# A change to a kernel

A Trainium2 kernel in raw Bass. Each change is traced through the code before it is run; then its result is given, and at the end why.

## The inputs

From the reference program:

~~~python
kernel_name = 'mk_early_fusion_embed_d2_tok_img1024_r4_2883b9'
~~~

The reference program's inputs, by name, type and shape:

~~~text
x: float32 [32, 96, 96, 3]
x_txt: int32 [32, 32]
L0_tok_W_proj: float32 [256, 768]
L0_tok_b_proj: float32 [256]
L0_tok_pos_emb: float32 [36, 256]
L0_txt_weights: float32 [1026, 256]
L0_attn_ln_gamma: float32 [256]
L0_attn_ln_beta: float32 [256]
L0_attn_Wq: float32 [32, 32]
L0_attn_bq: float32 [32]
L0_attn_Wk: float32 [32, 32]
L0_attn_bk: float32 [32]
L0_attn_Wv: float32 [32, 32]
L0_attn_bv: float32 [32]
L0_attn_Wp: float32 [32, 32]
L0_attn_u_bias: float32 [8, 32]
L0_attn_v_bias: float32 [8, 32]
L0_attn_Wo: float32 [256, 256]
L0_attn_bo: float32 [256]
L0_ffn_w1: float32 [1024, 256]
L0_ffn_conv_w: float32 [1024, 1, 3]
L0_ffn_conv_b: float32 [1024]
L0_ffn_w2: float32 [256, 1024]
L1_attn_qkv_w: float32 [48, 256]
L1_attn_qkv_b: float32 [48]
L1_attn_proj_w: float32 [256, 256]
L1_attn_proj_b: float32 [256]
L1_ffn_Wr: float32 [8, 256]
L1_ffn_br: float32 [8]
L1_ffn_W1: float32 [8, 1024, 256]
L1_ffn_b1: float32 [8, 1024]
L1_ffn_W2: float32 [8, 256, 1024]
L1_ffn_b2: float32 [8, 256]
~~~

## The kernel

This version passes the check below. Parts that the changes do not touch are left out, as marked.

~~~python
import numpy as np
import concourse.bass as bass
from concourse import mybir
from contextlib import ExitStack
F32 = mybir.dt.float32
BF16 = mybir.dt.bfloat16
I32 = mybir.dt.int32
U32 = mybir.dt.uint32
ALU = mybir.AluOpType
ACT = mybir.ActivationFunctionType
AX = mybir.AxisListType
RED = bass.bass_isa.ReduceOp
P = 128
B, S_IMG, S_TXT = 32, 36, 32
S = S_IMG + S_TXT
NTOK = B * S
D = 256
C = D // P
TILES = NTOK // P
PAIRS = TILES // 2
LN_STEPS = PAIRS + 1
HALF = 6
HALVES = ((0, 2 * HALF), (2 * HALF, TILES))
PARTS = (HALVES, tuple((t, min(t + 2, TILES)) for t in range(0, TILES, 2)), HALVES, HALVES)
# ... lines 25 to 27 left out
EGN = B // EG * S_IMG
NTXT = B * S_TXT
TAB = S_TXT + 2
H, DH = 8, 32
HC = H // C
DEEP = 4
SCORE_LAG = 4
LAG = 6
# ... lines 36 to 38 left out
FJ = FF // P
GB = 4
GN = GB * S
GROUPS = B // GB
# ... lines 43 to 45 left out
MAX_TILES = (NTOK + E * (P - 1)) // P
ON_POOL = 8
EPS = 1e-5
MAGIC = 1.5 * 2.0 ** 23
PSUM_W = 512
WE = C * FF + FJ * D
# ... lines 52 to 63 stand in the diff
def wait(e, sem, v):
    if isinstance(v, int) and v <= 0:
        return
    e.wait_ge(sem, v)
def program(nc, a, out):
    ctx = ExitStack()
    with ctx:
# ... lines 71 to 99 left out
        ident = sb("ident", [P, P])
        identb = sb("identb", [P, P], BF16)
        onesf = sb("onesf", [P, P])
# ... lines 103 to 120 left out
        convw = sb("convw", [P, FJ * 3])
# ... lines 122 to 174 left out
        x1 = [r.take([2 * D]) for _ in range(2)]
# ... lines 176 to 179 left out
        qdiag = [*(r.take([P]) for _ in range(TILES - 1)), last_tile[1]]
# ... lines 181 to 201 left out
        diag = r.take([len(PE_CHUNKS), 3, P])
        fo = [r.take([C, GN]) for _ in range(2)]
        ziT = yT_t[:, 0:NTOK].bitcast(BF16).rearrange("p (c n) -> p c n", c=C)
        rsb = yT_t[:, NTOK:2 * NTOK]
# ... lines 206 to 247 left out
        zeros = Region(moe_w, RAW_SLOT * WE, (RAW_SLOT + 1) * WE).take([MAX_TILES // 3 * D])
# ... lines 249 to 259 left out
        ps = ctx.enter_context(nc.psum_tensor("ps", [P, 8, PSUM_W], F32))
# ... lines 261 to 263 left out
        (pool_past, sync_past, ld_emb, ld_txt, ld_ln, ld_at, ld_w12, ld_ff, ld_a1, ld_pj, ld_rt, ld_b2, ld_pe,
         ld_moe, ld_moe5, ld_moe467,
         consts, iotas, txt_step, posb_ok, emb_mm, emb_out, txt_mm, txt_out,
         ln_tokps, ln_tok, ln_bn, ln_ba, ln_mv, ln_ve, ln_rstd, ln_z, ln_zT, ln_out,
         q_z, q_amax, q_step, q_inv, q_scaled, q_mul, q_diag, q_bps,
         wq_abs, wq_sum, wq_mean, wq_inv, wq_a, wq_b, wq_done, pj_done) = [sem(n) for n in (
             "pool_past sync_past ld_emb ld_txt ld_ln ld_at ld_w12 ld_ff ld_a1 ld_pj ld_rt ld_b2 ld_pe "
             "ld_moe ld_moe5 ld_moe467 "
             "consts iotas txt_step posb_ok emb_mm emb_out txt_mm txt_out "
             "ln_tokps ln_tok ln_bn ln_ba ln_mv ln_ve ln_rstd ln_z ln_zT ln_out "
             "q_z q_amax q_step q_inv q_scaled q_mul q_diag q_bps "
             "wq_abs wq_sum wq_mean wq_inv wq_a wq_b wq_done pj_done").split()]
        (at_bias, at_pbps, at_pbd, at_wvops, at_wvo, at_turn, at_free, at_vps, at_v, at_posps, at_posp, at_cps, at_s,
         at_mx, at_sub, at_p, at_pTps, at_pT, at_ctxps, at_rz, at_ctx, at_res, at_ones) = [
             sem(n) for n in (
                 "at_bias at_pbps at_pbd at_wvops at_wvo at_turn at_free at_vps at_v at_posps at_posp at_cps at_s "
                 "at_mx at_sub at_p at_pTps at_pT at_ctxps at_rz at_ctx at_res at_ones").split()]
        (ff_pad, ff_diag, ff_cv, ff_mm, ff_u, ff_t1, ff_t2, ff_s, ff_av, ff_mx, ff_tps, ff_scale, ff_dgs, ff_ips, ff_sps, ff_mr, ff_mul, ff_si, ff_ops, ff_fo, ff_res) = [sem(n) for n in (
             "ff_pad ff_diag ff_cv ff_mm ff_u ff_t1 ff_t2 ff_s ff_av ff_mx ff_tps ff_scale "
# ... lines 283 to 286 left out
        (z_kept, rt_c, rt_lgps, rt_lg, rt_step, rt_cntps, rt_pos, rt_te, rt_pps, rt_cb, sc_zero, sc_rows,
         mo_b1, mo_xTps, mo_xT, mo_hps, mo_ha, mo_hb, mo_yps, mo_y,
         fin_add, fin_pool, fin_pool_out, fin_out, st_zero) = [
            sem(n) for n in (
                "z_kept rt_c rt_lgps rt_lg rt_step rt_cntps rt_pos rt_te rt_pps rt_cb sc_zero sc_rows "
                "mo_b1 mo_xTps mo_xT mo_hps mo_ha mo_hb mo_yps mo_y "
                "fin_add fin_pool fin_pool_out fin_out st_zero").split()]
# ... lines 294 to 299 left out
        fin_in = [sem(f"fin_in{i}") for i in range(GATH)]
        block = ctx.enter_context(nc.Block())
        def tokps(par):
            return ps[:, par, :]
        def zTps(par):
# ... lines 305 to 316 stand in the diff
            return g * len(DVE_CHUNKS) + sum(c <= j for c in DVE_CHUNKS)
        def batches(part, order):
            for s in range(-1, B + LAG + 1):
                for name, lag in order:
                    if name in ("first", "second", "quant", "features"):
                        part[name](s)
                    elif 0 <= s - lag < B:
                        part[name](s - lag)
        def first_of(s):
# ... lines 326 to 332 left out
            if r == 3 and g - 2 in range(PAIRS - 1):
                return [("ln", g - 2, 0)]
# ... lines 335 to 345 left out
        steps = B + LAG + 1
        for s in range(-1, steps):
            for use in (*first_of(s), *((("ctxT", s - LAG),) if 0 <= s - LAG < B else ()), *second_of(s)):
                turns[use] = len(turns)
        for u in range(PAIRS - 1, LN_STEPS):
            turns["ln", u, 0] = len(turns)
        @block.sync
        def _(sp):
# ... lines 354 to 366 left out
            for t, n in ((convw, "conv_w"), (convb, "conv_b")):
                sp.dma_start(t[:, :], a[n]).then_inc(ld_ff, 16)
# ... lines 369 to 386 left out
            batches({"back": scores_back, "out": scores_out}, [("out", 0), ("back", 1)])
            sp.wait_ge(st_zero, 1)
            for n in range(3):
                k = MAX_TILES // 3 * P
                for rows in (xs, ys):
                    sp.dma_start(rows[n * k:(n + 1) * k, :].rearrange("(p t) d -> p (t d)", p=P),
                                 zeros).then_inc(sc_zero, 16)
# ... lines 394 to 428 left out
            for lo in range(ON_POOL, TILES, 3):
                hi = min(lo + 3, TILES)
                sp.wait_ge(fin_add, hi - ON_POOL)
                sp.dma_start(out[lo * P:hi * P, :].rearrange("(t p) d -> p t d", p=P), tm[:, lo:hi]
# ... lines 433 to 437 left out
        def _(gp):
            gp.iota(gidx, [[1, NTXT]], base=0, channel_multiplier=0,
                    allow_small_or_imprecise_dtypes=True).then_inc(iotas, 1)
            gp.iota(base.rearrange("p (b s) -> p b s", b=B), [[S_TXT, B], [0, S_TXT]], base=0,
# ... lines 442 to 444 left out
            gp.memset(ident[:, :], 0.0).then_inc(consts, 1)
            gp.memset(onesf[:, :], 1.0).then_inc(consts, 1)
# ... lines 447 to 450 left out
            gp.affine_select(out=ident[:, :], in_=ident[:, :], compare_op=ALU.not_equal, fill=1.0,
# ... lines 452 to 459 left out
            gp.tensor_copy(identb[:, :], ident[:, :]).then_inc(consts, 1)
            def past(gp):
                gp.sem_inc(pool_past, 1)
            def ln_rstd_part(k, part):
                lo, hi = PARTS[k][part]
                n = part_of(k, part) + 1
                gp.wait_ge(ln_mv, n)
                if k == 0:
                    gp.tensor_scalar(ve[:, lo:hi], var[:, lo:hi], 1.0 + EPS, EPS * EPS,
                                     ALU.mult, ALU.add).then_inc(ln_ve, 1)
                else:
                    gp.tensor_scalar(ve[:, lo:hi], var[:, lo:hi], EPS, None, ALU.add).then_inc(ln_ve, 1)
                gp.wait_ge(ln_ve, n)
                gp.tensor_tensor(rstd[:, lo:hi], ve[:, lo:hi], neg_half[:, lo:hi], ALU.pow).then_inc(ln_rstd, 1)
            def ln_rstd_all(k):
                for part in range(len(PARTS[k])):
                    ln_rstd_part(k, part)
            def step_diagonal(u):
                gp.wait_ge(q_step, u + 1)
                for t in range(2 * u, 2 * u + pairs(u)):
                    ins = gp.tensor_tensor(qdiag[t], ident[:, :], qstep[:, t:t + 1].to_broadcast([P, P]), ALU.mult)
                ins.then_inc(q_diag, 1)
# ... lines 482 to 487 stand in the diff
                        gp.wait_ge(wq_abs, n + 1)
                        gp.partition_all_reduce(wsum[:, 2 + n:3 + n], w1m[:, n:n + 1], P,
                                                RED.add).then_inc(wq_sum, 1)
            def subtract_max(b):
                gp.wait_ge(at_mx, b + 1)
                gp.tensor_tensor(sx[b % 2], sx[b % 2], mx[b % 2].unsqueeze(2).to_broadcast([S, H, S]),
                                 ALU.subtract).then_inc(at_sub, 1)
            def quant_scales(s):
                u, r = (s - LAG - 5) // GB, (s - LAG - 5) % GB
                if u in range(PAIRS - 1):
                    if r == 1:
# ... lines 499 to 522 stand in the diff
                gp.tensor_tensor(dgs, ident[0:S, 0:S].unsqueeze(1).to_broadcast([S, GB, S]),
                                 tk_out.unsqueeze(2).to_broadcast([S, GB, S]), ALU.mult).then_inc(ff_dgs, 1)
            def ff_add(g):
                gp.wait_ge(ff_fo, 2 * g + 2)
                at = slice(g * GN, (g + 1) * GN)
                gp.tensor_tensor(hT[:, :, at], hT[:, :, at], fo[g % 2], ALU.add).then_inc(ff_res, 1)
# ... lines 529 to 535 left out
            gp.wait_ge(rt_lg, LN_STEPS)
# ... lines 537 to 547 left out
            gp.wait_ge(z_kept, LN_STEPS)
# ... lines 549 to 573 left out
        def _(act):
# ... lines 575 to 578 left out
            for m in range(4):
                c, half = m // 2, m % 2
                act.wait_ge(txt_mm, m + 1)
                dst = hT[:, c].rearrange("p (b s) -> p b s", s=S)[:, half * B // 2:(half + 1) * B // 2, S_IMG:S]
                act.activation(dst, ps[:, 4 + m, 0:PSUM_W].rearrange("p (b s) -> p b s", s=S_TXT),
                               ACT.Copy).then_inc(txt_out, 1)
            for c in range(C):
                act.wait_ge(at_pbps, c + 1)
                act.activation(pbd[:, c], ps[:, 4 + c, 0:HC * SP1], ACT.Copy).then_inc(at_pbd, 1)
            def evac_tok(k):
                def step(u, par, n):
                    g = through(k, u)
                    act.wait_ge(ln_tokps, g + 1)
                    act.activation(tm_t[:, u * 2 * D:(u * 2 + n) * D], tokps(par)[:, 0:n * D],
                                   ACT.Copy).then_inc(ln_tok, 1)
                for u in range(LN_STEPS):
                    step(u, u % 2, pairs(u))
            def evac_zT(k):
                def step(u, par, n):
                    g = k * LN_STEPS + u
                    act.wait_ge(ln_zT, g + 1)
                    w = n * P
                    if k == 0:
                        for c in range(C):
                            ins = act.activation(yT[:, c, u * 2 * P:u * 2 * P + w], zTps(par)[:, c * w:(c + 1) * w],
                                                 ACT.Identity, bias=beta[:, c:c + 1], scale=gamma[:, c:c + 1])
                    elif k == 2:
                        src = zTps(par)[:, 0:C * w].rearrange("p (c n) -> p c n", c=C)
                        ins = act.activation(yT[:, :, u * 2 * P:u * 2 * P + w], src, ACT.Copy)
                    else:
                        wait(act, rt_lgps, u - 1)
                        src = zTps(par)[:, 0:C * w].rearrange("p (c n) -> p c n", c=C)
                        ins = act.activation(zTs[par][:, :, 0:w], src, ACT.Copy)
                    ins.then_inc(ln_out, 1)
                    if k == 3:
                        act.activation(hT_t[:, u * 2 * D:(u * 2 + n) * D], z[par][:, 0:n * D],
                                       ACT.Copy).then_inc(z_kept, 1)
                for u in range(LN_STEPS):
                    step(u, u % 2, pairs(u))
# ... lines 618 to 620 left out
            for k in range(C):
                act.wait_ge(at_wvops, k + 1)
                act.activation(wvo[:, k], ps[:, 4 + k, 0:D], ACT.Copy).then_inc(at_wvo, 1)
# ... lines 624 to 628 left out
            def evac_v(b):
                act.wait_ge(at_vps, b + 1)
                wait(act, at_ctxps, b - 1)
                act.activation(vaug[b % 2][:, :, 0:DH], ps[0:S, 1, 0:D].rearrange("p (h d) -> p h d", h=H),
                               ACT.Copy).then_inc(at_v, 1)
            def evac_ctxT(b):
                act.wait_ge(at_turn, turns["ctxT", b] + 1)
                act.activation(ctxT[b // GB % 2][:, :, b % GB * S:(b % GB + 1) * S],
                               ps[:, 0, 0:C * S].rearrange("p (c n) -> p c n", c=C), ACT.Copy).then_inc(at_free, 1)
            def evac_pT(b):
                act.wait_ge(at_pTps, b + 1)
                wait(act, at_ctxps, b)
                act.activation(prT.rearrange("p (a h) c -> p a (h c)", a=C), ps[0:S, 6:8, 0:HC * S],
                               ACT.Copy).then_inc(at_pT, 1)
            def evac_pos(b):
                act.wait_ge(at_posps, b + 1)
                wait(act, at_out[b % SHIFTS], 16 * (b // SHIFTS))
                act.activation(posp[b % SHIFTS], ps[0:S, 2:4, 0:HC * SP1], ACT.Copy).then_inc(at_posp, 1)
# ... lines 647 to 653 left out
                        act.activation(qv[g % 2][:, c], ps[:, 0, 0:GN], ACT.Identity, bias=bqv[:, c:c + 1])
                        act.activation(qu[g % 3][:, c], ps[:, 0, 0:GN], ACT.Identity,
                                       bias=bqu[:, c:c + 1]).then_inc(at_free, 1)
            def evac_ln(uses):
                for use in uses:
                    if use[0] == "ln":
# ... lines 660 to 675 stand in the diff
                    evac_features(u)
            act.wait_ge(at_bias, 1)
            batches({"features": features, "exp": exps, "v": evac_v, "ctxT": evac_ctxT, "pT": evac_pT, "pos": evac_pos,
                     "first": lambda s: (evac_q(first_of(s)), evac_ln(first_of(s))),
# ... lines 680 to 688 stand in the diff
                act.activation(tt[j], uu[j // 2][:, j % 2, :, 1:S + 1], ACT.Identity, bias=convb[:, j:j + 1],
                               scale=convw[:, 3 * j + 1:3 * j + 2]).then_inc(ff_t1, 1)
            def silu(g, j):
                if j == 0:
                    wait(act, ff_si, g - 1)
                dst = sv[g % 2]
                if j in PE_CHUNKS:
                    act.wait_ge(ff_cv, on_pe(g, j))
                    src = ps[:, CONV_BANKS[(on_pe(g, j) - 1) % 2], 0:GN]
                    act.activation(dst[:, j], src, ACT.Silu, bias=convb[:, j:j + 1]).then_inc(ff_s, 1)
# ... lines 699 to 705 left out
                act.activation(av[k % 2], sv[g % 2][:, 2 * k:2 * k + 2], ACT.Abs).then_inc(ff_av, 1)
            def out_scale(g):
                act.wait_ge(ff_sps, g + 1)
                wait(act, ff_fo, 2 * g)
                act.activation(mrs, ps[:, SCALE_BANK, 0:GN], ACT.Copy).then_inc(ff_mr, 1)
# ... lines 711 to 724 stand in the diff
                n = 2 if u < PAIRS else 1
                act.activation(tm_t[:, u * 2 * D:(u * 2 + n) * D], tokps(u % 2)[:, 0:n * D],
                               ACT.Copy).then_inc(ln_tok, 1)
            for u in range(5):
                tok_step(u)
            out_scale(GROUPS - 1)
            for u in range(5, LN_STEPS):
# ... lines 732 to 740 left out
            def evac_o7(g, par):
                act.wait_ge(a1_ops, g + 1)
                act.activation(o7[par], ps[0:HS, 4, 0:GN], ACT.Copy).then_inc(a1_o, 1)
# ... lines 744 to 757 left out
            def evac_x(i):
                act.wait_ge(mo_xTps, i + 1)
                wait(act, mo_hps, i - 1)
                act.activation(xT[i % 2], ps[:, 6 + i % 2, 0:D], ACT.Copy).then_inc(mo_xT, 1)
# ... lines 762 to 775 left out
        def _(dve):
# ... lines 777 to 786 left out
            step(dve.scalar_tensor_tensor(sepv, tokf, 4.0, gidx, ALU.is_equal, ALU.mult))
# ... lines 788 to 790 left out
            step(dve.scalar_tensor_tensor(padv, tokf, 1.0, padv, ALU.is_equal, ALU.mult))
# ... lines 792 to 798 left out
            step(dve.scalar_tensor_tensor(runs, runs, 1.0, runp, ALU.add, ALU.mult))
# ... lines 800 to 806 left out
            for g in range(EG):
                for c in range(C):
                    m = g * C + c
                    dve.wait_ge(emb_mm, m + 1)
                    nb = B // EG
# ... lines 812 to 815 left out
            def ternary_part(b):
# ... lines 817 to 823 left out
                elif b == 2:
                    dve.wait_ge(wq_sum, 2)
                    dve.tensor_scalar(w1m[:, :], wsum[:, 2:4], 1.0 / (D * FF), EPS, ALU.mult,
# ... lines 827 to 829 left out
                elif b == 3:
                    dve.wait_ge(wq_inv, 1)
                    for n, raw in enumerate((w1raw, w2raw)):
                        dve.tensor_scalar(raw, raw, wsum[:, n:n + 1], MAGIC, ALU.mult, ALU.add).then_inc(wq_a, 1)
# ... lines 834 to 836 left out
                elif b in (6, 7):
                    dve.wait_ge(wq_b, n + 1)
                    dve.tensor_scalar(wi_n, raw, 1.0, None, ALU.min).then_inc(wq_done, 1)
# ... lines 840 to 844 left out
            def moments(k, part):
                lo, hi = PARTS[k][part]
                b, m = bnv[:, lo:hi], bsum[:, :, lo:hi]
                n = 2 * part_of(k, part)
                dve.wait_ge(ln_bn, k * LN_STEPS + (hi + 1) // 2)
                dve.tensor_tensor(m[:, 0], b[:, :, 2], b[:, :, 5], ALU.add)
                dve.tensor_tensor(m[:, 1], b[:, :, 1], b[:, :, 4], ALU.subtract)
                dve.tensor_tensor(m[:, 2], b[:, :, 1], b[:, :, 4], ALU.add).then_inc(ln_ba, 1)
                dve.wait_ge(ln_ba, n + 1)
                dve.scalar_tensor_tensor(m[:, 3], m[:, 1], 0.25, m[:, 1], ALU.mult, ALU.mult)
                dve.tensor_scalar(mean[:, lo:hi], m[:, 2], 0.5, None, ALU.mult).then_inc(ln_ba, 1)
                dve.wait_ge(ln_ba, n + 2)
                dve.scalar_tensor_tensor(var[:, lo:hi], m[:, 0], 1.0 / D, m[:, 3], ALU.mult,
                                         ALU.add).then_inc(ln_mv, 1)
            def gather_stats(k):
                for u in range(HALF):
                    stats(k, u, u % 2, 2)
                moments(k, 0)
                for u in range(HALF, LN_STEPS):
                    stats(k, u, u % 2, pairs(u))
                moments(k, 1)
            def normalise(k):
                def step(u, par, n):
                    g = k * LN_STEPS + u
# ... lines 869 to 871 left out
                    for m in range(n):
                        t = 2 * u + m
                        ins = dve.tensor_scalar(z[par][:, m * D:(m + 1) * D], tm[:, t], mean[:, t:t + 1],
                                                rstd[:, t:t + 1], ALU.subtract, ALU.mult)
                    ins.then_inc(ln_z, 1)
                for u in range(LN_STEPS):
# ... lines 878 to 881 left out
                    step(u, u % 2, pairs(u))
# ... lines 883 to 891 left out
            def norm_ctx(b):
# ... lines 893 to 898 left out
                dve.tensor_tensor(ctxn, c_ps[:, :, 0:DH], rz.unsqueeze(2).to_broadcast([S, H, DH]),
                                  ALU.mult).then_inc(at_ctx, 1)
# ... lines 901 to 909 left out
            def evac_ko(uses):
                for use in uses:
                    what, g, c = use
                    if what in ("q", "ln"):
# ... lines 914 to 919 left out
                    else:
                        wait(dve, at_cps, GB * (g - 1))
                        for h in range(HC):
                            ins = dve.tensor_scalar(
                                kbd[g % 2][:, c].rearrange("p b (h n) -> p b h n", h=HC)[:, :, h],
                                ps[:, 0, 0:GN].rearrange("p (b n) -> p b n", b=GB), bk0[:, 0:1], hmask[:, h:h + 1],
                                ALU.add, ALU.mult)
                        ins.then_inc(at_free, 1)
            def quant_stats(u):
                dve.wait_ge(at_free, turns["ln", u, 0] + 1)
                for m in range(pairs(u)):
                    t = 2 * u + m
                    ins = dve.bn_stats(bn[:, t * 6:(t + 1) * 6], x1[u % 2][:, m * D:(m + 1) * D])
                ins.then_inc(ln_bn, 1)
            def quant_largest(u):
                n = pairs(u)
                dve.wait_ge(ln_rstd, part_of(1, u) + 1)
                for m in range(n):
                    t = 2 * u + m
                    x = x1[u % 2][:, m * D:(m + 1) * D]
                    ins = dve.tensor_scalar(x, x, mean[:, t:t + 1], rstd[:, t:t + 1], ALU.subtract, ALU.mult)
                ins.then_inc(q_z, 1)
                dve.wait_ge(q_z, u + 1)
                dve.tensor_reduce(amax[:, 2 * u:2 * u + n],
                                  x1[u % 2][:, 0:n * D].rearrange("p (t d) -> p t d", t=n), AX.X, ALU.max,
                                  apply_absolute_value=True).then_inc(q_amax, 1)
            def quant_round(u):
                n = pairs(u)
                at = slice(2 * u, 2 * u + n)
                dve.wait_ge(q_amax, u + 1)
                dve.tensor_scalar(qstep[:, at], amax[:, at], EPS, 1.0 / 127.0, ALU.max, ALU.mult).then_inc(q_step, 1)
                dve.wait_ge(q_step, u + 1)
                dve.reciprocal(qinv[:, at], qstep[:, at]).then_inc(q_inv, 1)
                dve.wait_ge(q_inv, u + 1)
                for m in range(n):
                    t = 2 * u + m
                    x = x1[u % 2][:, m * D:(m + 1) * D]
                    dve.tensor_scalar(x, x, qinv[:, t:t + 1], MAGIC, ALU.mult, ALU.add).then_inc(q_scaled, 1)
                dve.wait_ge(q_scaled, 2 * u + n)
                for m in range(n):
                    ins = dve.tensor_scalar(zq[2 * u + m], x1[u % 2][:, m * D:(m + 1) * D], -MAGIC, None, ALU.add)
                ins.then_inc(q_mul, 1)
            def quant(s):
                u, r = (s - LAG - 5) // GB, (s - LAG - 5) % GB
                if u in range(PAIRS - 1):
                    if r == 0:
                        quant_stats(u)
                    elif r == 1:
                        moments(1, u)
                    elif r == 2:
                        quant_largest(u)
                    else:
                        quant_round(u)
            dve.wait_ge(consts, 10)
            batches({"norm": norm_ctx, "add": add_scores, "max": row_max, "ternary": ternary_part, "quant": quant,
# ... lines 975 to 986 stand in the diff
                dve.wait_ge(ln_out, LN_STEPS + min(g + 2, LN_STEPS))
                if g > 0:
                    wait(dve, ff_cv, on_pe(g - 1, 2 * p + 1))
                    wait(dve, ff_t2, 2 * on_dve(g - 1, 2 * p + 1))
                b = UP_BANKS[n % 2]
                dve.tensor_tensor(uu[p][:, :, :, 1:S + 1],
                                  ps[:, b:b + 2, 0:GN].rearrange("p j (b s) -> p j b s", b=GB),
                                  rsb[:, g * GN:(g + 1) * GN].rearrange("p (b s) -> p b s", b=GB)
                                  .unsqueeze(1).to_broadcast([P, 2, GB, S]), ALU.mult).then_inc(ff_u, 1)
            def taps(g, j):
# ... lines 997 to 999 left out
                dve.scalar_tensor_tensor(tt[j], u[:, :, 0:S], convw[:, 3 * j:3 * j + 1], tt[j],
                                         ALU.mult, ALU.add).then_inc(ff_t2, 1)
                dve.wait_ge(ff_t2, 2 * n - 1)
                dve.scalar_tensor_tensor(tt[j], u[:, :, 2:S + 2], convw[:, 3 * j + 2:3 * j + 3], tt[j],
                                         ALU.mult, ALU.add).then_inc(ff_t2, 1)
# ... lines 1005 to 1012 left out
            def token_scales(g):
                dve.wait_ge(ff_tps, g + 1)
                dve.tensor_reduce(tk_max, ps[0:S, SCALE_BANK, 0:GB * P].rearrange("p (b k) -> p b k", b=GB),
                                  AX.X, ALU.max).then_inc(ff_scale, 1)
                dve.wait_ge(ff_scale, 5 * g + 1)
                dve.tensor_scalar(tk_s, tk_max, EPS, 1.0 / 127.0, ALU.max, ALU.mult).then_inc(ff_scale, 1)
# ... lines 1019 to 1021 left out
                dve.tensor_scalar(tk_out, tk_s, w1m[0:S, 1:2], None, ALU.mult).then_inc(ff_scale, 1)
                dve.wait_ge(ff_scale, 5 * g + 3)
                wait(dve, ff_ips, g)
                dve.tensor_tensor(dgi, ident[0:S, 0:S].unsqueeze(1).to_broadcast([S, GB, S]),
                                  tk_inv.unsqueeze(2).to_broadcast([S, GB, S]), ALU.mult).then_inc(ff_scale, 1)
            def scale_up(g, half):
                dve.wait_ge(ff_ips, g + 1)
                x = sv[g % 2][:, half * JP:(half + 1) * JP]
                dve.tensor_tensor(x, x, ps[:, SCALE_BANK, 0:GN].unsqueeze(1).to_broadcast([P, JP, GN]),
                                  ALU.mult).then_inc(ff_mul, 1)
# ... lines 1032 to 1035 left out
            def ff_out_half(g, c):
                dve.wait_ge(ff_ops, 2 * g + c + 1)
                dve.wait_ge(ff_mr, g + 1)
                wait(dve, ff_res, g - 1)
                dve.tensor_tensor(fo[g % 2][:, c], ps[:, DOWN_BANK, 0:GN], mrs, ALU.mult).then_inc(ff_fo, 1)
            def pair_stats(*us):
                for u in us:
                    stats(2, u, u % 2, pairs(u))
            dve.wait_ge(ff_pad, JP)
# ... lines 1045 to 1050 stand in the diff
                taps(g, 1)
# ... lines 1052 to 1061 stand in the diff
                if g > 0:
# ... lines 1063 to 1068 stand in the diff
                    round_si(g - 1)
            larger(GROUPS - 1, 3)
            largest(GROUPS - 1)
            token_scales(GROUPS - 1)
            ff_out_half(GROUPS - 2, 0)
            ff_out_half(GROUPS - 2, 1)
# ... lines 1075 to 1081 left out
            moments(2, 0)
            pair_stats(6, 7, 8)
            moments(2, 1)
# ... lines 1085 to 1092 left out
            def mask7(g, par):
                dve.wait_ge(a1_wps, g + 1)
                dve.tensor_tensor(w7[par], ps[0:S, 3, 0:GN].rearrange("p (b n) -> p b n", b=GB),
                                  cmask[:, :].unsqueeze(1).to_broadcast([S, GB, S]), ALU.mult).then_inc(a1_w, 1)
# ... lines 1097 to 1111 left out
            dve.wait_ge(ln_out, 3 * LN_STEPS)
# ... lines 1113 to 1127 left out
            dve.wait_ge(rt_lgps, LN_STEPS)
            dve.tensor_tensor(lgv, ps[:, 4, 0:TILES * E].rearrange("p (t e) -> p t e", e=E),
                              br[:, :].unsqueeze(1).to_broadcast([P, TILES, E]), ALU.add).then_inc(rt_lg, LN_STEPS)
# ... lines 1131 to 1136 left out
            dve.wait_ge(rt_lg, LN_STEPS)
            rstep(dve.tensor_reduce(rcol, lgv, AX.X, ALU.max))
            rstep(dve.tensor_tensor(rt, lgv, rcol.unsqueeze(2).to_broadcast([P, TILES, E]), ALU.is_equal))
            rstep(dve.tensor_tensor(rt, rt, rev.unsqueeze(1).to_broadcast([P, TILES, E]), ALU.mult))
# ... lines 1141 to 1150 left out
            rstep(dve.tensor_tensor_scan(tend, onesf[:, 0:E], nt, 0.0, ALU.mult, ALU.add))
            rstep(dve.tensor_tensor(tst, tend, nt, ALU.subtract))
            rstep(dve.tensor_scalar(tst, tst, float(P), None, ALU.mult))
# ... lines 1154 to 1156 left out
            rstep(dve.tensor_tensor(rt, rt, oh, ALU.mult))
# ... lines 1158 to 1161 left out
            for par in range(2):
                rstep(dve.tensor_scalar(cntp[0:1, par:par + 1], tend[0:1, E - 1:E], 0.5, (0.25, -0.25)[par],
                                        ALU.mult, ALU.add))
            rstep(dve.tensor_scalar(cntp[0:1, 0:2], cntp[0:1, 0:2], MAGIC, -MAGIC, ALU.add, ALU.add))
            dve.tensor_scalar(used[:, :], cntp[0:1, 0:2], 16.0, None, ALU.mult)
# ... lines 1167 to 1200 left out
        def _(pe):
# ... lines 1202 to 1220 left out
            def to_tokens(k, *us):
                for u in us:
# ... lines 1223 to 1227 left out
                    for m in range(pairs(u)):
                        t = 2 * u + m
                        for c in range(C):
                            ins = pe.transpose(tokps(u % 2)[:, m * D + c * P:m * D + (c + 1) * P],
                                               hT[:, c, t * P:(t + 1) * P], ident[:, :])
                    ins.then_inc(ln_tokps, 1)
            def to_features(k):
                for u in range(LN_STEPS):
                    par, n, g = u % 2, pairs(u), k * LN_STEPS + u
                    pe.wait_ge(ln_z, (k - 1 if k > 1 else k) * LN_STEPS + u + 1)
                    wait(pe, ln_out, g - 1)
                    for c in range(C):
                        for m in range(n):
                            lo = c * n * P + m * P
                            ins = pe.transpose(zTps(par)[:, lo:lo + P], z[par][:, m * D + c * P:m * D + (c + 1) * P],
                                               ident[:, :])
# ... lines 1244 to 1246 left out
            to_tokens(0, *range(LN_STEPS))
            pe.wait_ge(ld_at, 160)
            pe.wait_ge(at_pbd, 2)
# ... lines 1250 to 1266 left out
            def values(b):
                wait(pe, at_ctx, b)
                for c in range(C):
                    ins = pe.transpose(ps[0:S, 1, c * P:(c + 1) * P], yT[:, c, b * S:(b + 1) * S], ident[:, :])
                ins.then_inc(at_vps, 1)
            def transpose_ctx(b):
# ... lines 1273 to 1275 left out
                for c in range(C):
                    ins = pe.transpose(ps[:, 0, c * S:(c + 1) * S], flat[:, c * P:(c + 1) * P], ident[0:S, 0:S])
                ins.then_inc(at_turn, 1)
            def transpose_p(b):
                pe.wait_ge(at_p, b + 1)
                wait(pe, at_pT, b)
                for h in range(H):
                    ins = pe.transpose(ps[0:S, 6 + h // HC, h % HC * S:(h % HC + 1) * S], pr[b % 2][:, h],
                                       ident[0:S, 0:S])
# ... lines 1285 to 1293 left out
            def context(b):
                pe.wait_ge(at_pT, b + 1)
# ... lines 1296 to 1300 left out
            def project(uses):
                for use in uses:
                    what, g, c = use
                    wait(pe, at_free, turns[use])
                    if what == "ln":
# ... lines 1306 to 1312 stand in the diff
                            ins = pe.matmul(ps[:, 0, 0:GN], wvo[:, k, c * P:(c + 1) * P], ctxT[g % 2][:, k],
                                            start=(k == 0), stop=(k == C - 1))
                    else:
                        w = wq_bd if what == "q" else wk_bd
                        ins = pe.matmul(ps[:, 0, 0:GN], w[:, :], yT[:, c, g * GN:(g + 1) * GN],
                                        start=True, stop=True)
                    ins.then_inc(at_turn, 1)
# ... lines 1320 to 1335 stand in the diff
                if features_at(s):
                    pe.wait_ge(at_s, B)
                    pe.wait_ge(at_posp, B)
                for u in features_at(s):
                    quant_features(u)
            pe.wait_ge(ln_out, LN_STEPS)
            pe.wait_ge(at_bias, 1)
            pe.wait_ge(at_wvo, C)
            pe.wait_ge(at_ones, 2)
            batches({"content": content, "v": values, "ctxT": transpose_ctx, "pT": transpose_p, "pos": position,
                     "context": context, "first": lambda s: project(first_of(s)),
# ... lines 1347 to 1359 stand in the diff
                    for c in range(C):
                        ins = pe.matmul(ps[:, UP_BANKS[n % 2] + m, 0:GN], w1v[:, c, j * P:(j + 1) * P],
                                        ziT[:, c, g * GN:(g + 1) * GN], start=(c == 0), stop=(c == C - 1))
                ins.then_inc(ff_mm, 1)
            def convolve(g, j):
                n = on_pe(g, j) - 1
                pe.wait_ge(ff_u, JP * g + j // 2 + 1)
                if n > 1:
                    before = PE_CHUNKS[(n - 2) % len(PE_CHUNKS)]
                    wait(pe, ff_s, (n - 2) // len(PE_CHUNKS) * FJ + before + 1)
                for k in range(3):
                    ins = pe.matmul(ps[:, CONV_BANKS[n % 2], 0:GN], diag[:, PE_CHUNKS.index(j), k],
                                    uu[j // 2][:, j % 2, :, k:k + S], start=(k == 0), stop=(k == 2))
                ins.then_inc(ff_cv, 1)
# ... lines 1374 to 1379 stand in the diff
                ins.then_inc(ff_tps, 1)
            def spread_inverse(g):
                pe.wait_ge(ff_scale, 5 * g + 5)
                pe.matmul(ps[:, SCALE_BANK, 0:GN], onesf[0:S, :], dgi.rearrange("p b s -> p (b s)"),
                          start=True, stop=True).then_inc(ff_ips, 1)
            def spread_scale(g):
                pe.wait_ge(ff_mul, 2 * g + 2)
                pe.wait_ge(ff_dgs, g + 1)
                pe.matmul(ps[:, SCALE_BANK, 0:GN], onesf[0:S, :], dgs.rearrange("p b s -> p (b s)"),
                          start=True, stop=True).then_inc(ff_sps, 1)
# ... lines 1390 to 1406 stand in the diff
                        largest_T(g - 1)
                    if p == 2 and g > 0:
                        spread_inverse(g - 1)
                    for j in (2 * p, 2 * p + 1):
                        if j in PE_CHUNKS:
# ... lines 1412 to 1489 left out
            to_tokens(3, *range(LN_STEPS))
            def z_transposed(u, par, n):
                g = 3 * LN_STEPS + u
                pe.wait_ge(ln_z, 2 * LN_STEPS + u + 1)
                wait(pe, ln_out, g - 1)
                for c in range(C):
                    for m in range(n):
                        lo = c * n * P + m * P
                        ins = pe.transpose(zTps(par)[:, lo:lo + P], z[par][:, m * D + c * P:m * D + (c + 1) * P],
                                           ident[:, :])
                ins.then_inc(ln_zT, 1)
            def router(u, par, n):
                pe.wait_ge(ln_out, 3 * LN_STEPS + u + 1)
# ... lines 1503 to 1509 left out
            for u in range(1, LN_STEPS):
                z_transposed(u, u % 2, pairs(u))
                router(u - 1, (u - 1) % 2, 2)
            router(PAIRS, 0, 1)
# ... lines 1514 to 1522 left out
            def rows_T(i):
                pe.wait_ge(mo_xin[i % 2], 16 * (i // 2) + 16)
                wait(pe, mo_xT, i - 1)
                for c in range(C):
                    ins = pe.transpose(ps[:, 6 + i % 2, c * P:(c + 1) * P], xt[i % 2][:, c * P:(c + 1) * P],
                                       ident[:, :])
# ... lines 1529 to 1562 left out
def lay_out(i):
# ... lines 1564 to 1567 left out
    def heads(w):
        m = np.zeros((P, P), w.dtype)
# ... lines 1570 to 1576 left out
    pe = np.zeros((S, D), np.float32)
    pe[:, 0::2] = np.sin(pos * div)
    pe[:, 1::2] = np.cos(pos * div)
    pe_bd = np.zeros((P, C, HC, SP1), np.float32)
    for c in range(C):
        for h in range(HC):
            lo = (c * HC + h) * DH
            pe_bd[h * DH:(h + 1) * DH, c, h, 1:] = pe[:, lo:lo + DH].T
    hp = 6
    patches = (i["x"].reshape(B, hp, 16, hp, 16, 3).transpose(0, 1, 3, 2, 4, 5)
# ... lines 1587 to 1623 left out
def kernel(**inputs):
# ... lines 1625 to 1636 left out
    return r.results[0]["out_rows"].reshape(B, S, D)
~~~

## The check

Each version is built for the chip and then run in the instruction-level simulator with its race detector on. The run must end, and the outputs must be finite and agree with the reference within bounds. A version can fail by a data race, a semaphore race, a deadlock, NaN or inf, wrong values, a read of memory that it has not written, or a refusal by the build. The simulator fills memory that was never written with NaN and refuses most reads of bytes that still belong to an earlier tile.

## Change 1, to the kernel above

~~~diff
--- before.py
+++ after.py
@@ -52,12 +52,13 @@
 W_EARLY = 3
 HEAD_SLOT = 3
 W1_BUFS = 3
+LATE = 6
 DIAG_SLOT, RAW_SLOT = 4, 5
 JP = FJ // 2
 NPAIR = GROUPS * JP
 PE_CHUNKS = (0, 2, 4, 5, 6, 7)
 DVE_CHUNKS = (1, 3)
-UP_BANKS = (0, 6)
+UP_BANKS = (6, 0)
 CONV_BANKS = (2, 3)
 SCALE_BANK = 4
 DOWN_BANK = 5
@@ -305,12 +306,18 @@
             return ps[:, 2 + par, :]
         def pairs(u):
             return 2 if u < PAIRS else 1
+        def rows_bank(u):
+            return 0 if u < PAIRS - 1 else DOWN_BANK
+        def features_ps(u):
+            return zTps(u % 2) if u < LATE else ps[:, DOWN_BANK if u == PAIRS else SCALE_BANK, 0:D]
+        def scales_ps(u):
+            return ps[:, 4 + u % 2, 0:2 * P] if u < LATE else ps[:, DOWN_BANK if u == PAIRS else SCALE_BANK, D:D + 2 * P]
         def part_of(k, part):
             return sum(len(PARTS[i]) for i in range(k)) + part
         def through(k, u):
             return (k - (k > 1)) * LN_STEPS + u
         def features_at(s):
-            return {B + LAG - 2: (0, 1), B + LAG - 1: (2, 3), B + LAG: (4,)}.get(s, ())
+            return {B + LAG - 2: (0, 1), B + LAG - 1: (2, 3), B + LAG: (4, 5)}.get(s, ())
         def on_pe(g, j):
             return g * len(PE_CHUNKS) + sum(c <= j for c in PE_CHUNKS)
         def on_dve(g, j):
@@ -482,6 +489,15 @@
             ln_rstd_all(0)
             for par in range(2):
                 gp.memset(vaug[par][:, :, DH:DH + 1], 1.0).then_inc(at_ones, 1)
+            def tap_diagonals(b):
+                if b == 0:
+                    gp.wait_ge(ld_ff, 32)
+                    gp.wait_ge(at_pbd, 2)
+                if b < 3 * len(PE_CHUNKS):
+                    n, k = b // 3, b % 3
+                    j = PE_CHUNKS[n]
+                    gp.tensor_scalar(diag[:, n, k], ident[:, :], convw[:, 3 * j + k:3 * j + k + 1], None,
+                                     ALU.mult).then_inc(ff_diag, 1)
             def weight_sums(b):
                 if b == 2:
                     for n in range(2):
@@ -499,24 +515,17 @@
                         ln_rstd_part(1, u)
                     if r == 3:
                         step_diagonal(u)
-            batches({"sub": subtract_max, "weights": weight_sums, "quant": quant_scales},
-                    [("sub", SCORE_LAG), ("weights", 0), ("quant", 0)])
-            gp.wait_ge(wq_done, 2)
-            gp.memset(zeros, 0.0).then_inc(st_zero, 1)
-            gp.wait_ge(ld_ff, 32)
-            gp.wait_ge(at_pbd, 2)
-            for n, j in enumerate(PE_CHUNKS):
-                for k in range(3):
-                    ins = gp.tensor_scalar(diag[:, n, k], ident[:, :], convw[:, 3 * j + k:3 * j + k + 1], None,
-                                           ALU.mult)
-            ins.then_inc(ff_diag, 1)
-            for u in (PAIRS - 1, PAIRS):
-                ln_rstd_part(1, u)
-                step_diagonal(u)
+            batches({"sub": subtract_max, "weights": weight_sums, "quant": quant_scales, "taps": tap_diagonals},
+                    [("sub", SCORE_LAG), ("weights", 0), ("quant", 0), ("taps", 0)])
             gp.wait_ge(at_cps, B)
             for u in uu:
                 gp.memset(u[:, :, :, 0:1], 0.0)
                 gp.memset(u[:, :, :, S + 1:S + 2], 0.0).then_inc(ff_pad, 1)
+            for u in (PAIRS - 1, PAIRS):
+                ln_rstd_part(1, u)
+                step_diagonal(u)
+            gp.wait_ge(wq_done, 2)
+            gp.memset(zeros, 0.0).then_inc(st_zero, 1)
             def scale_diagonal(g):
                 gp.wait_ge(ff_scale, 5 * g + 4)
                 wait(gp, ff_sps, g)
@@ -660,16 +669,18 @@
                         u = use[1]
                         act.wait_ge(at_turn, turns[use] + 1)
                         wait(act, q_mul, u - 1)
-                        act.activation(x1[u % 2][:, 0:pairs(u) * D], ps[:, 0, 0:pairs(u) * D],
+                        act.activation(x1[u % 2][:, 0:pairs(u) * D], ps[:, rows_bank(u), 0:pairs(u) * D],
                                        ACT.Copy).then_inc(at_free, 1)
             def evac_features(u):
                 n = pairs(u) * P
                 act.wait_ge(ln_zT, LN_STEPS + u + 1)
                 act.wait_ge(at_vps, B)
-                src = zTps(u % 2).bitcast(BF16)[:, 0:C * n].rearrange("p (c n) -> p c n", c=C)
+                if u >= LATE:
+                    act.wait_ge(q_bps, u + 1)
+                src = features_ps(u).bitcast(BF16)[:, 0:C * n].rearrange("p (c n) -> p c n", c=C)
                 act.activation(ziT[:, :, u * 2 * P:u * 2 * P + n], src, ACT.Copy)
                 act.wait_ge(q_bps, u + 1)
-                act.activation(rsb[:, u * 2 * P:u * 2 * P + n], ps[:, 4 + u % 2, 0:n], ACT.Copy,
+                act.activation(rsb[:, u * 2 * P:u * 2 * P + n], scales_ps(u)[:, 0:n], ACT.Copy,
                                scale=w1m[:, 0:1]).then_inc(ln_out, 1)
             def features(s):
                 for u in features_at(s):
@@ -680,9 +691,6 @@
                      "second": lambda s: evac_q(second_of(s))},
                     [("exp", LAG - 1), ("first", 0), ("pT", LAG - 1), ("v", LAG - 1), ("pos", 0), ("ctxT", LAG),
                      ("second", 0), ("features", 0)])
-            evac_ln([("ln", PAIRS - 1, 0), ("ln", PAIRS, 0)])
-            for u in range(5, LN_STEPS):
-                evac_features(u)
             def tap_mid(g, j):
                 act.wait_ge(ff_u, JP * g + j // 2 + 1)
                 wait(act, ff_s, (g - 1) * FJ + j + 1)
@@ -711,14 +719,24 @@
             act.wait_ge(ld_ff, 32)
             for g in range(GROUPS):
                 tap_mid(g, 1)
+                if g == 0:
+                    evac_ln([("ln", PAIRS - 1, 0)])
                 silu(g, 0)
                 if g > 1:
                     out_scale(g - 2)
+                if g == 1:
+                    evac_features(PAIRS)
                 tap_mid(g, 3)
                 for j in range(1, FJ):
                     silu(g, j)
                     if j % 2 == 1:
                         magnitude(g, j // 2)
+                    if g == 0 and j == 1:
+                        evac_ln([("ln", PAIRS, 0)])
+                    if g == 0 and j == 5:
+                        evac_features(PAIRS - 2)
+                if g == 0:
+                    evac_features(PAIRS - 1)
             out_scale(GROUPS - 2)
             def tok_step(u):
                 act.wait_ge(ln_tokps, through(2, u) + 1)
@@ -975,12 +993,6 @@
                      "first": lambda s: evac_ko(first_of(s)), "second": lambda s: evac_ko(second_of(s))},
                     [("norm", LAG), ("add", SCORE_LAG), ("first", 0), ("max", SCORE_LAG), ("ternary", 0), ("second", 0),
                      ("quant", 0)])
-            for u in (PAIRS - 1, PAIRS):
-                quant_stats(u)
-                moments(1, u)
-            for u in (PAIRS - 1, PAIRS):
-                quant_largest(u)
-                quant_round(u)
             def dequant(n):
                 g, p = n // JP, n % JP
                 dve.wait_ge(ff_mm, n + 1)
@@ -1045,6 +1057,9 @@
             dequant(0)
             for g in range(GROUPS):
                 dequant(JP * g + 1)
+                if g == 0:
+                    quant_stats(PAIRS - 1)
+                    moments(1, PAIRS - 1)
                 if g > 0:
                     larger(g - 1, 3)
                     largest(g - 1)
@@ -1052,10 +1067,17 @@
                 dequant(JP * g + 2)
                 if g > 0:
                     token_scales(g - 1)
+                else:
+                    quant_stats(PAIRS)
+                    moments(1, PAIRS)
                 taps(g, 3)
+                if g == 0:
+                    quant_largest(PAIRS - 1)
                 if g > 1:
                     ff_out_half(g - 2, 0)
                 dequant(JP * g + 3)
+                if g == 0:
+                    quant_round(PAIRS - 1)
                 larger(g, 1)
                 if g > 1:
                     ff_out_half(g - 2, 1)
@@ -1063,6 +1085,9 @@
                     scale_up(g - 1, 0)
                 if g + 1 < GROUPS:
                     dequant(JP * g + 4)
+                if g == 0:
+                    quant_largest(PAIRS)
+                    quant_round(PAIRS)
                 larger(g, 2)
                 if g > 0:
                     scale_up(g - 1, 1)
@@ -1306,7 +1331,7 @@
                         for m in range(pairs(g)):
                             t = 2 * g + m
                             for k in range(C):
-                                ins = pe.transpose(ps[:, 0, m * D + k * P:m * D + (k + 1) * P],
+                                ins = pe.transpose(ps[:, rows_bank(g), m * D + k * P:m * D + (k + 1) * P],
                                                    hT[:, k, t * P:(t + 1) * P], ident[:, :])
                     elif what == "out":
                         for k in range(C):
@@ -1320,16 +1345,16 @@
             def quant_features(u):
                 n = pairs(u)
                 pe.wait_ge(q_mul, u + 1)
-                wait(pe, ln_out, LN_STEPS + u - 1)
+                wait(pe, ln_out, LN_STEPS + (u if u == PAIRS - 1 else u - 1))
                 for c in range(C):
                     for m in range(n):
                         lo = c * n * P + m * P
-                        ins = pe.transpose(zTps(u % 2).bitcast(BF16)[:, lo:lo + P],
+                        ins = pe.transpose(features_ps(u).bitcast(BF16)[:, lo:lo + P],
                                            zq[2 * u + m][:, c * P:(c + 1) * P], identb[:, :])
                 ins.then_inc(ln_zT, 1)
                 pe.wait_ge(q_diag, u + 1)
                 for m in range(n):
-                    ins = pe.matmul(ps[:, 4 + u % 2, m * P:(m + 1) * P], onesf[:, :], qdiag[2 * u + m],
+                    ins = pe.matmul(scales_ps(u)[:, m * P:(m + 1) * P], onesf[:, :], qdiag[2 * u + m],
                                     start=True, stop=True)
                 ins.then_inc(q_bps, 1)
             def features(s):
@@ -1347,13 +1372,12 @@
                      "second": lambda s: project(second_of(s)), "features": features},
                     [("content", SCORE_LAG), ("first", 0), ("pT", LAG - 1), ("v", LAG - 1), ("pos", 0), ("ctxT", LAG),
                      ("context", LAG - 1), ("second", 0), ("features", 0)])
-            project([("ln", PAIRS - 1, 0), ("ln", PAIRS, 0)])
-            for u in range(5, LN_STEPS):
-                quant_features(u)
             w1v = w1i.rearrange("p (c f) -> p c f", c=C)
             w2v = w2i.rearrange("p (j d) -> p j d", j=FJ)
             def up(n):
                 g, p = n // JP, n % JP
+                if p == 0:
+                    pe.wait_ge(ln_out, LN_STEPS + min(g + 2, LN_STEPS))
                 wait(pe, ff_u, n - 1)
                 for m in range(2):
                     j = 2 * p + m
@@ -1374,6 +1398,8 @@
             def largest_T(g):
                 pe.wait_ge(ff_mx, 4 * g + 4)
                 wait(pe, ff_mr, g)
+                if g == 0:
+                    pe.wait_ge(ln_out, LN_STEPS + PAIRS)
                 for b in range(GB):
                     ins = pe.transpose(ps[0:S, SCALE_BANK, b * P:(b + 1) * P], am[g % 2][:, b * S:(b + 1) * S],
                                        ident[:, :])
@@ -1390,17 +1416,29 @@
             def down(g, c):
                 pe.wait_ge(ff_si, g + 1)
                 wait(pe, ff_fo, 2 * g + c)
+                if g == 0:
+                    pe.wait_ge(ln_out, 2 * LN_STEPS)
                 for j in range(FJ):
                     ins = pe.matmul(ps[:, DOWN_BANK, 0:GN], w2v[:, j, c * P:(c + 1) * P], si[:, j],
                                     start=(j == 0), stop=(j == FJ - 1))
                 ins.then_inc(ff_ops, 1)
-            pe.wait_ge(ln_out, 2 * LN_STEPS)
             pe.wait_ge(wq_done, 2)
-            pe.wait_ge(ff_diag, 1)
+            pe.wait_ge(ff_diag, 3 * len(PE_CHUNKS))
+            pe.wait_ge(at_pT, B)
             up(0)
+            pe.wait_ge(ln_out, LN_STEPS + LATE)
+            project([("ln", PAIRS - 1, 0)])
             up(1)
             for g in range(GROUPS):
                 for p in range(JP):
+                    if g == 0 and p == 1:
+                        project([("ln", PAIRS, 0)])
+                    if g == 0 and p == 3:
+                        quant_features(PAIRS - 2)
+                    if g == 1 and p == 0:
+                        quant_features(PAIRS - 1)
+                    if g == 1 and p == 1:
+                        quant_features(PAIRS)
                     if p == 0 and g > 1:
                         spread_scale(g - 2)
                     if p == 1 and g > 0:
~~~

### Trace

Step 1, hunks in order.
- Constants: `LATE = 6`; `UP_BANKS` becomes (6, 0).
- Helpers: `rows_bank`, `features_ps`, `scales_ps`; `features_at` at s = B+LAG gives (4, 5).
- Pool: `tap_diagonals` builds `diag` inside the batches, one `ff_diag` each; after them pads, then the last rstd/diagonals, then `zeros`.
- Act: `evac_ln` uses `rows_bank`; `evac_features` uses new banks and an added `q_bps` wait; the tail (u = 5..8, ln 7, 8) moves into group loops 0 and 1.
- DVE: quant tail for 7 and 8 moves into g = 0.
- PE: `project`, `quant_features`, `up`, `largest_T`, `down` get banks or waits; the tail moves into the loop; `ff_diag` wait is 3*6.

Step 2, sizes. NTOK = 2176, TILES = 17, PAIRS = 8, LN_STEPS = 9, GN = 272, GROUPS = 8, FJ = 8, JP = 4. Late features are u = 6, 7 (bank 4) and 8 (bank 5). `ps[:, bank, 0:D]` as BF16 holds 512 elements, exactly C*n = 512 for n = 256. Scales take words 256..511, so both fit one 2 KiB bank. PE transposes and matmuls still write PSUM, and ScalarE reads it, which is legal.

Step 3, do transposes and scale matmuls in one bank disturb each other? The PSUM page of the Trainium skill says `first_mm` clears bits, not data, over the bank. Nothing accumulates here, so the transposed data survives. PE writing the scale half while Act reads the feature half would be a bank collision; `if u >= LATE: act.wait_ge(q_bps, u + 1)` stands before the read and closes it.

Step 4, bank 4 and bank 5 succession.
- u = 4 scales use bank 4, u = 5 scales bank 5. Before `project([("ln", 7, 0)])` PE waits `ln_out` 9+6 = 15, so features 0..5 are evacuated. Row bank 5 is free.
- ln 8 also writes bank 5; `wait(pe, at_free, turns[use])` demands the ln 7 evacuation.
- u = 6 waits `ln_out` 14, bank 4 being last read by u = 4; u = 7 waits 9+7 = 16, so u = 6 is gone.
- u = 8 in bank 5 waits `q_mul` 9, which follows the evacuation of rows 8 through x1.
- `largest_T(0)` waits 17 before reusing bank 4; `down(0, ...)` waits 18 before bank 5.
All five handovers have a wait.

Step 5, up banks. `up(0)` writes banks 6 and 7, which `transpose_p` filled; `pe.wait_ge(at_pT, B)` covers the last Act read. `up(1)` writes banks 0 and 1. The ln 7 project just before waited for every earlier turn on `at_free`, covering bank 0. Bank 1 values are evacuated by Act before the last ctxT evacuation on the same in-order queue, which that count includes. Context output is read by `norm_ctx` before `transpose_ctx`. CONV banks 2 and 3 were last feature banks of u = 4, 5, covered by 15.
At the end, n = 31 now sits in banks 0 and 1, which token transposes reuse. `convolve(7, 6)` already waits `ff_u` 32 on PE; the place of the following `to_tokens` is left out.

Step 6, does `up` read ziT before it is written? Group g needs columns up to 272(g+1); features through g+1 give 256(g+2). For g = 0, 272 against 512; g = 6, 1904 against 2048; g = 7 needs all nine. `pe.wait_ge(ln_out, LN_STEPS + min(g + 2, LN_STEPS))` at p = 0 matches, and `dequant` has the same wait for rsb. That read is ordered.

Step 7, can g = 0 deadlock?
- PE: up(0), ln 7, up(1). Act: tap_mid(0,1) needs `ff_u` 1, from dequant(0), which needs `ff_pad` 4; Pool's pads now come ahead of its waits on DVE's late quant, so this is available.
- Act then evacuates ln 7 (`q_mul` 6 from the batches). DVE does dequant(1), quant_stats(7), moments(7): `ln_bn` 17 = 9+8.
- PE p = 1 projects ln 8. Act takes silu(0,0), tap_mid(0,3), silu(0,1), evac ln 8, with taps(0,1) ahead of dequant(2) on DVE. quant_stats(8) follows and `ln_bn` reaches 18.
- quant_largest(7) needs rstd 7 from Pool; quant_round(7) gives `q_step` 8, releasing Pool to rstd 8; DVE's quant_largest(8) comes after dequant(4). No circle.
- PE p = 2 convolve(0,5) needs `ff_s` 3, before Act's j = 5 feature evacuation. At p = 3 quant_features(6) needs `q_mul` 7 and `q_diag` 7, both from the batches.

Step 8, g = 1. PE at p = 0 needs `q_mul` 8, `q_diag` 8, `ln_out` 16; Act waits for this after silu(0,7), whose convolution was issued at (0,3). convolve(1,0) needs `ff_s` 7, already past. Then quant_features(8) at p = 1 needs `q_mul` 9 and `q_diag` 9, both produced in g = 0. Act waits for it after silu(1,0), issued at p = 0. token_scales(0) comes after largest_T(0), which needs 17, reached by then. down(0) needs 18; `round_si(0)` sits late in DVE's g = 1, so its `ff_si` wait is already later than Act's evacuation. The chain runs forward.

Step 9, counts. In the batches features 4 and 5 run at s = 38; quant 5 rounds at s = 34, so `q_mul` 6 and `q_diag` 6 come in time. `ln_zT`, `q_bps` and `ln_out` still rise in order of u. `ff_diag` gets 18 increments for b = 0..17 and the wait is 18.

Step 10, `st_zero` moved behind Pool's late diagonals. SP waits on it after its score batches; `ld_ff` was issued earlier. No printed g = 0 wait depends on a later SP transfer.

Step 11, memory shared by region. `diag` is now written from b = 0, during attention, guarded by `ld_ff` 32 and `at_pbd` 2. Formerly Pool had first passed all `at_mx` waits, so those would have implied more. What the bytes held is left out. x1, zq and qdiag now live beside tt, sv and uu of g = 0; uu's pads formerly could run before the last quant reads, so uu appears disjoint, but the layout of tt and sv is left out. No printed line shows an overlap.

Step 12, weighing. All printed bank handovers, counts and queue orders close. The riskiest new access is the late feature data in bank 4 beside scale work, closed by the `ln_out` 16 and 17 waits and the `q_bps` wait. What remains is region aliasing of `diag` or the feed-forward buffers, which would show as a data race where nothing orders the accesses. The forecast is a pass.

Verdict before the run: it passes the check (chance of passing: 70 in 100).

### Result

The version passed the check.

## Why change 1 passed

A near version failed with a data race:

~~~text
PsumBankConflict: PSUM bank conflict (core 0): DVE READ(ps) and the earlier PE WRITE(ps) both use PSUM bank 0, partitions 0-31, and nothing orders them: the earlier instruction is PE instruction #1026 and engine DVE is only synchronized with PE instructions through #1012.
Prior Instruction I-6646 :  PE Matmult out=[dt.float32@ps_set:[[4096, 128], [1, 272]]] in=[dt.bfloat16@yT_set+2176:[[8704, 128], [1, 272]], dt.bfloat16@wi_set+1024:[[4096, 128], [1, 128]]] start_tensor_calc=False stop_tensor_calc=True tile_size=(128, 128) tile_position=(0, 0) 
[cut]
~~~

From that version to this one (the hunks that bear on the fault; 7 others are left out):

~~~diff
--- before.py
+++ after.py
@@ -59,5 +59,5 @@
 PE_CHUNKS = (0, 2, 4, 5, 6, 7)
 DVE_CHUNKS = (1, 3)
-UP_BANKS = (0, 6)
+UP_BANKS = (6, 0)
 CONV_BANKS = (2, 3)
 SCALE_BANK = 4
@@ -1418,5 +1425,7 @@
             pe.wait_ge(wq_done, 2)
             pe.wait_ge(ff_diag, 3 * len(PE_CHUNKS))
+            pe.wait_ge(at_pT, B)
             up(0)
+            pe.wait_ge(ln_out, LN_STEPS + LATE)
             project([("ln", PAIRS - 1, 0)])
             up(1)
~~~

The weakest place was the first `up` matmuls, issued while attention's last bank 0 use may still be unread. The code's rule in attention is that bank 0 is reused only after an `at_free` count. `up` has no such wait; `wait(pe, at_free, turns[use])` sits in `project`.

The near version had `UP_BANKS = (0, 6)`, so `up(0)` wrote bank 0 before the `project` of ln 7. The message's write reads `wi_set+1024` and `yT_set+2176` with `start_tensor_calc=False`: chunk j = 0, c = 1, group 0, the second matmul of `up(0)`. DVE knew PE only through #1012. Features 4 and 5 add 12 PE instructions (8 transposes, 4 matmuls), and `up(0)` up to c = 1 adds two: 1026. So #1012 fits the end of the last `project` inside the batches, and the DVE read is likely `evac_ko` of that turn; the message does not name it.

With (6, 0), `up(0)` takes banks 6 and 7, guarded by `pe.wait_ge(at_pT, B)`. `up(1)` takes banks 0 and 1, after the ln 7 `project` has waited for every earlier turn. Before the change, both ln projects preceded `up(0)`. The PSUM page says that a PE write and a VectorE read sharing bank and quadrant collide.

On a chip. No chip run of this version is shown, and a pass in the simulator leaves that open.

The trace in hindsight. The forecast was right. Step 5 decided it: the ln 7 project "waited for every earlier turn on `at_free`" before `up(1)` touches bank 0, which is the order the near version lacked for `up(0)`. Step 4's "All five handovers" is a miscount: it lists seven (ln 7, ln 8, features 6, 7 and 8, `largest_T(0)`, `down(0)`), each with a wait. Step 1 is wrong that the tail u = 5..8 moves into the group loops: feature u = 5 moves into the batches through `features_at`, as the same step's (4, 5) says, and only u = 6, 7 and 8 go into groups 0 and 1.

Step 5's context reads and its token transposes after n = 31, and step 11's overlap of `diag`, x1, zq and qdiag with feed-forward buffers, rested on left-out lines. The pass settles these for the simulator only. Step 12 ranked bank 4 as the riskiest, while the near failure was in bank 0.

To carry over. When work is moved ahead of the tail that used to drain a PSUM bank, find the first write into that bank in the new issue order and check that a wait on its last reader precedes that write on the same queue.
